# A change to a kernel

A Trainium2 kernel in raw Bass. Each change is traced through the code before it is run; then its result is given, and at the end why.

## The inputs

The reference program's inputs, by name, type and shape:

~~~text
x: float32 [8, 512, 256]
ctx_1024: float32 [8, 1601, 256]
L0_attn_past_kv: float32 [16, 16, 16]
L0_attn_W_qkv: float32 [256, 768]
L0_attn_gn_weight: float32 [16]
L0_attn_gn_bias: float32 [16]
L0_xattn_Wq: float32 [256, 256]
L0_xattn_bq: float32 [256]
L0_xattn_Wk: float32 [256, 256]
L0_xattn_bk: float32 [256]
L0_xattn_Wv: float32 [256, 256]
L0_xattn_bv: float32 [256]
L0_xattn_Wo: float32 [256, 256]
L0_xattn_bo: float32 [256]
L0_ffn_gate_w: float32 [8, 256]
L0_ffn_lb_bias: float32 [8]
L0_ffn_expert_gate_w: float32 [8, 128, 256]
L0_ffn_expert_up_w: float32 [8, 128, 256]
L0_ffn_expert_down_w: float32 [8, 256, 128]
L0_ffn_shared_gate_w: float32 [256, 256]
L0_ffn_shared_up_w: float32 [256, 256]
L0_ffn_shared_down_w: float32 [256, 256]
~~~

## The kernel

This version passes the check below. Parts that the changes do not touch are left out, as marked.

~~~python
from contextlib import ExitStack
import numpy as np
import concourse.bass as bass
from concourse import mybir
F32 = mybir.dt.float32
BF16 = mybir.dt.bfloat16
F32R = mybir.dt.float32r
ALU = mybir.AluOpType
ACT = mybir.ActivationFunctionType
AX = mybir.AxisListType
P = 128
B, T, D, H = 8, 512, 256, 16
HD = D // H
TT = T // P
KT = D // P
HT = P // HD
NT = B * TT
S = 1601
SC = -(-S // P)
EPS = 1e-5
def widths(total, step):
    return [min(step, total - i) for i in range(0, total, step)]
# ... lines 23 to 30 stand in the diff
            return ctx.enter_context(nc.sbuf_tensor(name, shape, dt))
        def sem(name):
            return ctx.enter_context(nc.semaphore(name))
        ps = ctx.enter_context(nc.psum_tensor("r_ps", [P, 8, 512], F32))
        ident = sb("r_ident", [P, P])
# ... lines 36 to 42 stand in the diff
        wqkv = sb("r_wqkv", [P, KT, 3 * D])
        w_parts = [sb(f"r_w{part}", [P, KT, 3 * D], F32R) for part in ("_rounded", "_rest")]
        past = sb("r_past", [P, KT, HD])
        gw = sb("r_gw", [P, KT])
        gb = sb("r_gb", [P, KT])
        past_bd = sb("r_past_bd", [P, KT, P])
# ... lines 49 to 55 stand in the diff
        vz = sb("r_vz", [P, TT, H // 2, 4, HD])
# ... lines 57 to 63 stand in the diff
        rmv = sb("r_rmv", [P, 2])
        rs2 = sb("r_rs2", [P, 2])
        gs2 = sb("r_gs2", [P, 2])
# ... lines 67 to 69 left out
        std = sb("r_std", [P, TT])
        rstd = sb("r_rstd", [P, TT])
        ga = sb("r_ga", [P, KT])
# ... lines 73 to 79 stand in the diff
        stats_ready, stats_filled = sem("stats_ready"), sem("stats_filled")
        affine_ready, y_ready, y_filled = sem("affine_ready"), sem("y_ready"), sem("y_filled")
        x1_ready, vz_zero = sem("x1_ready"), sem("vz_zero")
        ident_loaded = sem("ident_loaded")
# ... lines 84 to 89 stand in the diff
            sp.dma_start(x_all[:, 0:TT, :], io["x"][0].rearrange("(n p) d -> p n d", p=P)).then_inc(x_loaded, 16)
            sp.dma_start(ident[:], io["ident"]).then_inc(ident_loaded, 16)
            sp.dma_start(wqkv[:], io["wqkv"].rearrange("(k p) n -> p k n", p=P)).then_inc(rw_loaded, 16)
            for t, name in ((kscale, "kscale"), (qdecay, "qdecay"), (headmask, "headmask"),
                            (blockmask, "blockmask"), (chunkdecay, "chunkdecay"), (meanw, "meanw"),
                            (decay, "decay"), (past, "past"), (gw, "gw"), (gb, "gb")):
# ... lines 96 to 102 left out
        def _(pe):
            def v_of(c, f):
                return vz[:, c, f * HT // 2:(f + 1) * HT // 2, 0:4:3, :]
            def turn_y(b):
                pe.wait_ge(y_ready, (b + 1) * KT)
# ... lines 108 to 115 left out
            def stats(b):
                pe.wait_ge(stats_ready, b + 1)
                pe.matmul(ps[:, R_BANKS, 0:2], meanw[:], rs2[:], start=True, stop=True).then_inc(stats_filled, 1)
            def turn_rows(b, bank):
                pe.wait_ge(xn_ready, b + 1)
                for f in range(KT):
                    o = bank()
                    for t in range(TT):
                        m = pe.transpose(ps[:, o, t * P:(t + 1) * P], xn[:, t, f * P:(f + 1) * P], ident[:])
                    m.then_inc(filled, 1)
            def product(out_, lhs, rhs):
                for n, (l, r) in enumerate(SPLIT_PASSES):
                    for kk in range(KT):
                        m = pe.matmul(out_, lhs(l, kk), rhs(r, kk), start=n == 0 and kk == 0,
                                      stop=n == len(SPLIT_PASSES) - 1 and kk == KT - 1)
# ... lines 131 to 144 stand in the diff
                    for f in range(KT):
                        product(ps[:, bank(), :],
                                lambda l, kk: w_parts[l][:, kk, part * D + f * P:part * D + (f + 1) * P],
                                lambda r, kk: xnT[r][:, kk, :]).then_inc(filled, 1)
                for c in range(TT):
                    o = bank()
# ... lines 151 to 176 stand in the diff
                    for f in range(KT):
                        pe.matmul(ps[:, o, f * P:(f + 1) * P], past_bd[:, f, :], qT[:, f, c * P:(c + 1) * P],
                                  start=f == 0, stop=False, skip_group_check=True)
                        if c:
                            pe.matmul(ps[:, o, f * P:(f + 1) * P], state[:, c, f, :], qg[:, f, c * P:(c + 1) * P],
                                      start=False, stop=False, skip_group_check=True)
                    for f in range(KT):
                        for odd in range(2):
                            for pair in range(HT // 2):
                                h = f * HT + 2 * pair + odd
                                m = pe.matmul(ps[32 * pair:32 * (pair + 1), o, f * P:(f + 1) * P],
                                              vz[:, c, h // 2, 2 * odd:2 * odd + 2, :].rearrange("p x d -> p (x d)"),
                                              probs[:, c % 2, h, :], start=False,
                                              stop=f == KT - 1 and odd == 1 and pair == HT // 2 - 1,
# ... lines 191 to 197 stand in the diff
                    if c == 1 and not (isinstance(b, int) and b == 0):
                        turn_y(b - 1)
                    states(c - 1)
                    output(c - 1)
# ... lines 202 to 208 stand in the diff
            pe.wait_ge(rw_split, 1)
            pe.wait_ge(consts, 16 * NCONST)
            pe.wait_ge(past_ready, 1)
            batch(0)
            with pe.Fori(1, B - 1) as b:
                batch(b)
            batch(B - 1, last=True)
            stats(B - 1)
            turn_y(B - 1)
        @block.scalar
        def _(act):
# ... lines 220 to 247 stand in the diff
        def _(pool):
            nc.gpsimd.memset(vz[:], 0.0).then_inc(vz_zero, 1)
            pool.wait_ge(rw_rounded, 1)
# ... lines 251 to 257 stand in the diff
                                        ALU.mult).then_inc(q_decayed, 1)
            def group_norm(b):
# ... lines 260 to 266 stand in the diff
                decay_q(b)
                group_norm(b - 1)
            group_norm(B - 1)
        @block.vector
        def _(dve):
            steps = [0]
            base = [0]
            def link(ins):
                steps[0] += 1
                ins.then_inc(link_r, 1)
                dve.wait_ge(link_r, base[0] + steps[0])
            def carry_wait():
                nc.vector.memset(carrier[:], 0.0)
            def row_moments(b):
                for t in range(TT):
                    ins = nc.vector.bn_stats(bst[:, t, :], x_all[:, bass.ds(b * TT + t, 1), :].rearrange("p o d -> p (o d)"))
# ... lines 283 to 287 left out
                nc.vector.tensor_scalar(var[:], lmv[:, :, 1], EPS, None, ALU.add).then_inc(var_ready, 1)
# ... lines 289 to 291 left out
            def normalise(b, n):
                dve.wait_ge(std_ready, n)
                link(nc.vector.reciprocal(rstd[:], std[:]))
                for t in range(TT):
                    ins = nc.vector.tensor_scalar(xn[:, t, :], x_all[:, bass.ds(b * TT + t, 1), :].rearrange("p o d -> p (o d)"),
                                                  lmv[:, t, 0:1], rstd[:, t:t + 1], ALU.subtract, ALU.mult)
                ins.then_inc(xn_ready, 1)
            def second_moments(b):
                for half in range(2):
                    dve.wait_ge(y_filled, b * 2 + (half + 1))
                    xb = x_all[:, bass.ds(b * TT + 2 * half, 2), :]
                    nc.vector.tensor_tensor(xb, xb, ps[:, Y_BANKS[half], :].rearrange("p (t d) -> p t d", t=2),
                                            ALU.add).then_inc(x1_ready, 1)
# ... lines 305 to 307 left out
            def keep_second(b, n):
                out = ln2[:, bass.ts(b, TT), :]
# ... lines 310 to 317 stand in the diff
                nc.vector.scalar_tensor_tensor(out=rs2[:, 1:2], in0=rmv[:, 0:1], scalar=rmv[:, 0:1],
                                               in1=rmv[:, 1:2], op0=ALU.mult, op1=ALU.add).then_inc(stats_ready, 1)
            def batch_variance(b):
                dve.wait_ge(stats_filled, b + 1)
                link(nc.vector.tensor_copy(gs2[:], ps[:, R_BANKS, 0:2]))
                link(nc.vector.tensor_scalar(rmv[:, 0:1], gs2[:, 0:1], gs2[:, 0:1], None, ALU.mult))
                link(nc.vector.tensor_scalar(rmv[:, 1:2], gs2[:, 1:2], rmv[:, 0:1], EPS, ALU.subtract, ALU.add))
                nc.vector.tensor_copy(var[:], rmv[:, 1:2].broadcast_to([P, TT])).then_inc(var_ready, 1)
            def batch_affine(n):
                dve.wait_ge(std_ready, n)
                link(nc.vector.reciprocal(rstd[:], std[:]))
# ... lines 329 to 383 stand in the diff
                    second_moments(b - 1)
                states(0)
                output(0)
                if not first:
                    keep_second(b - 1, roots + 2)
                scores(2)
                if not last:
# ... lines 391 to 393 left out
                if not last:
                    normalise(b + 1, roots + (1 if first else 3))
                scores(3)
                states(2)
# ... lines 398 to 411 stand in the diff
            for f in range(KT):
                ins = nc.vector.scalar_tensor_tensor(out=past_bd[:, f, :].rearrange("p (h e) -> p h e", h=HT),
                                                     in0=past_h[:, f], scalar=float(D), in1=mask_h[:, f],
                                                     op0=ALU.mult, op1=ALU.mult)
            ins.then_inc(past_ready, 1)
            dve.wait_ge(vz_zero, 1)
            batch(0, 1, first=True)
            base[0], steps[0] = steps[0], 0
            before = base[0]
            with dve.Fori(1, B - 1) as b:
                base[0] = (b - 1) * R_LINKS + before
                batch(b, 3 * b - 1)
# ... lines 424 to 430 stand in the diff
            keep_second(B - 1, 3 * B)
G = 4
GH = H // G
# ... lines 434 to 436 left out
XR = NB * HD
MR = 2
ROWS = 64
# ... lines 440 to 470 left out
        for c, item in zip(chunks, items):
# ... lines 472 to 487 left out
def work_of(prev, following):
    first = [[[] for _ in range(SC)] for _ in range(G)]
# ... lines 490 to 519 left out
def drains(items, by_act):
    return sum((item[0] in BY_ACT) == by_act for item in items)
PLANS = [work_of(b > 0, b < B - 1) for b in range(B)]
# ... lines 523 to 540 left out
        self.rows = (B - 1) * TT
class CrossInputs:
    def __init__(self, nc, ctx):
        def sb(name, shape):
            return ctx.enter_context(nc.sbuf_tensor(name, shape, F32))
        def sem(name):
            return ctx.enter_context(nc.semaphore(name))
# ... lines 548 to 561 left out
def cross_attention(nc, x_all, ln2, io, given, stats):
    with ExitStack() as ctx:
        def sb(name, shape, dt=F32):
            return ctx.enter_context(nc.sbuf_tensor(name, shape, dt))
        def sem(name):
            return ctx.enter_context(nc.semaphore(name))
        ps = ctx.enter_context(nc.psum_tensor("x_ps", [P, 8, 512], F32))
# ... lines 569 to 583 left out
        probs = sb("x_probs", [P, 2 * GH, T])
# ... lines 585 to 587 left out
        xn, xnT = o_all, oT
# ... lines 589 to 596 left out
        filled, drained_v, drained_a = sem("w_filled"), sem("w_drained_v"), sem("w_drained_a")
# ... lines 598 to 608 left out
        def split(engine, ops, dst, n, count, w):
            engine.wait_ge(drained_a, count)
            whole = rest[:, n % WHOLE, 0:w]
            ops.tensor_tensor(dst(0), whole, zero[:].broadcast_to([P, w]), ALU.add).then_inc(split_step, 1)
            engine.wait_ge(split_step, n + 1)
            ops.tensor_tensor(dst(1), whole, dst(0), ALU.subtract).then_inc(split_done, 1)
            engine.wait_ge(split_done, n + 1)
        def split_q(engine, ops, b, f, i, count):
            if b:
                engine.wait_ge(q_spilled, b * 16)
            c, w = Q_COLS[i]
            split(engine, ops, lambda j: qp[:, f, j, c:c + w], b * SPLITS + f * NQ + i, count, w)
        def split_k(engine, ops, b, f, i, count):
            c, w = K_COLS[i]
            if f:
                engine.wait_ge(k_spilled[0], b * 16 + 16)
            elif b:
                engine.wait_ge(k_spilled[1], b * 16)
            else:
                engine.wait_ge(ones_loaded, 16 * 2 * G)
# ... lines 629 to 631 left out
        def _(sp):
# ... lines 633 to 639 left out
            def load_group(b, g):
# ... lines 641 to 645 left out
                for dst, src, parts in ((qst[g], q_dram, QPARTS), (kst[g], k_dram, KPARTS)):
                    for half in range(2):
                        for n, part in enumerate(parts):
                            at = half * ROWS + n * HD
                            rows = src[b, f, part, lo:lo + GH * HD, :].rearrange("(j h d) c -> h d j c", h=2, d=HD)
                            sp.dma_start(dst[at:at + HD, :, :].bitcast(F32), rows[half]).then_inc(kq_loaded[g], 16)
            def attended(b, g):
                sp.wait_ge(s_filled, GH * (b * CHUNKS + (g + 1) * SC))
            def load_shift(g, count):
                sp.wait_ge(drained_a, count)
# ... lines 656 to 672 left out
            for b in range(B):
                following = b < B - 1
                if following:
                    sp.wait_ge(drained_a, done(b - 1, ("v", SC - 1)))
                    if b == 0:
                        sp.wait_ge(drained_a, done(LEADER, ("k", KT - 1, NK - 1)))
# ... lines 679 to 695 left out
        def _(pe):
            pe.wait_ge(consts, 16 * NCONST)
            def tail(o, g, pair, half, t):
                rows = slice(half * ROWS, half * ROWS + XR)
                return pe.matmul(o[:, t * TAIL:(t + 1) * TAIL], qst[g][rows, pair, t * P:(t + 1) * P],
                                 kst[g][rows, pair, TAIL_AT:S], start=True, stop=True)
            def fill(b, n, g=0):
                item = STREAM[n]
                kind = item[0]
                if n >= W_BANKS:
                    pe.wait_ge(drained_a if STREAM[n - W_BANKS][0] in BY_ACT else drained_v, NTH[n - W_BANKS])
# ... lines 707 to 711 left out
                elif kind == "q":
                    _, f, i = item
                    pe.wait_ge(drained_a, done(b, ("xnT", 1)))
# ... lines 715 to 718 left out
                elif kind == "k":
                    _, f, i = item
# ... lines 721 to 732 left out
                elif kind == "max":
                    _, mg, pair, half, t, i = item
                    if (pair, half, t, i) == (0, 0, 0, 0):
                        pe.wait_ge(kq_loaded[mg], KQ * (1 if b < 0 else b + 1 + (mg <= g)))
                    rows = slice(half * ROWS, half * ROWS + XR)
                    m = pe.matmul(o, qst[mg][rows, pair, t * P:(t + 1) * P], kst[mg][rows, pair, i * 512:(i + 1) * 512],
                                  start=True, stop=True)
                elif kind == "tails":
                    _, mg, pair, half = item
# ... lines 742 to 747 left out
                    m0.then_inc(filled, 1)
                elif kind == "shift":
                    pe.wait_ge(drained_v, done(b, ("tails", item[1], PAIRS - 1, 1)))
# ... lines 751 to 758 left out
                elif kind == "oT":
                    pe.wait_ge(drained_v, done(b, ("norm", G - 1)))
# ... lines 761 to 763 left out
                elif kind == "wo":
                    pe.wait_ge(drained_a, done(b, ("oT", 1)))
# ... lines 766 to 770 left out
                m.then_inc(filled, 1)
# ... lines 772 to 788 left out
            def scores(b, g, c, pair):
                w = min(P, S - c * P)
                for h in (1, 0):
# ... lines 792 to 794 left out
                    rows = slice(h * ROWS, h * ROWS + XR + MR)
                    pe.matmul(ps[0:w, n % S_BANKS, :], kst[g][rows, pair, c * P:c * P + w],
                              qst[g][rows, pair, :], start=True, stop=True).then_inc(s_filled, 1)
# ... lines 798 to 809 left out
            for b in range(B):
                for g in range(G):
                    pe.wait_ge(m_loaded, MLOADS * (b * G + g + 1))
                    for c in range(SC):
                        first, pieces, second = PLANS[b][g][c]
# ... lines 815 to 827 left out
        def _(act):
            def drain(b, n, g=0):
                item = STREAM[n]
                kind = item[0]
                o = ps[:, WORK + n % W_BANKS, :]
                if kind == "q":
                    _, f, i = item
                    keep_whole(o, bq[:, f:f + 1], (b + 1) * SPLITS + f * NQ + i, Q_COLS[i][1], n)
                elif kind == "k":
                    _, f, i = item
                    keep_whole(o, bk[:, f:f + 1], (b + 1) * SPLITS + KT * NQ + f * NK + i, K_COLS[i][1], n)
                elif kind == "v":
# ... lines 840 to 843 left out
                    act.wait_ge(filled, n + 1)
                    nc.scalar.activation(v_all[0:w, c, :], o[0:w, 0:D], ACT.Copy).then_inc(drained_a, 1)
                elif kind == "xnT":
                    if b > 0:
                        act.wait_ge(drained_v, done(b, ("wo", 1)))
                    act.wait_ge(filled, n + 1)
                    nc.scalar.activation(xnT[:, item[1], :], o, ACT.Copy).then_inc(drained_a, 1)
                elif kind == "oT":
                    act.wait_ge(filled, n + 1)
                    nc.scalar.activation(oT[:, item[1], :], o, ACT.Copy).then_inc(drained_a, 1)
                elif kind == "shift":
                    if b >= 0:
                        act.wait_ge(m_loaded, (b * G + g + 1) * MLOADS)
                    act.wait_ge(filled, n + 1)
                    nc.scalar.activation(mrows[:], o[0:GH * MR, :], ACT.Copy).then_inc(drained_a, 1)
            def keep_whole(o, bias, i, w, n):
                if i >= WHOLE:
                    act.wait_ge(split_done, i - WHOLE + 1)
                act.wait_ge(filled, n + 1)
                nc.scalar.activation(rest[:, i % WHOLE, 0:w], o[:, 0:w], ACT.Identity, bias=bias).then_inc(drained_a, 1)
            def evacuate(group):
                act.wait_ge(pv_used, group * SC)
                nc.scalar.activation(ou[:], ps[:, PV, :], ACT.Copy).then_inc(pv_evac, 1)
# ... lines 867 to 871 left out
            for b in range(B):
                for g in range(G):
                    for c in range(SC):
                        w = min(P, S - c * P)
                        for pair in range(2):
                            x = b * CHUNKS + g * SC + c
                            for s in range(GH * x + 2 * pair, GH * x + 2 * pair + 2):
# ... lines 879 to 881 left out
                                nc.scalar.activation(probs[0:w, s % (2 * GH), :], ps[0:w, s % S_BANKS, :],
                                                     ACT.Exp, scale=HD ** -0.5).then_inc(exp_done, 1)
                            if c == 1 and pair == 0 and (b or g):
                                if b and g == 0:
                                    act.wait_ge(drained_v, done(b - 1, ("norm", G - 2)))
                                elif b and g == 1:
                                    act.wait_ge(drained_v, done(b, ("norm", G - 1)))
                                elif g >= 2:
                                    act.wait_ge(drained_v, done(b, ("norm", g - 2)))
# ... lines 891 to 895 left out
            act.wait_ge(drained_v, done(B - 1, ("norm", G - 2)))
# ... lines 897 to 901 left out
        def _(pool):
# ... lines 903 to 906 left out
            def place_v(g):
                for rows, lo, hi in ((P, 0, SC - 1), (S - (SC - 1) * P, SC - 1, SC)):
                    cols = slice(g * GH * HD, (g + 1) * GH * HD)
                    nc.gpsimd.tensor_tensor(
                        vst[g][0:rows, lo:hi, :, 0:HD],
                        v_all[0:rows, lo:hi, cols].rearrange("p c (j d) -> p c j d", d=HD),
                        bv[0:rows, cols].rearrange("p (j d) -> p j d", d=HD).unsqueeze(1).broadcast_to(
                            [rows, hi - lo, GH, HD]), ALU.add).then_inc(v_ready, 1)
# ... lines 915 to 944 left out
        def _(dve):
            steps = [0]
            def link(ins):
                steps[0] += 1
                ins.then_inc(link_x, 1)
                dve.wait_ge(link_x, steps[0])
# ... lines 951 to 956 left out
            def drain(b, n, g=0):
                item = STREAM[n]
                kind = item[0]
                o = ps[:, WORK + n % W_BANKS, :]
                dve.wait_ge(filled, n + 1)
                if kind == "max":
                    _, _, pair, half, t, i = item
                    nc.vector.tensor_reduce(out=mx[:, 2 * pair + half, t, i:i + 1], in_=o, axis=AX.X,
                                            op=ALU.max).then_inc(drained_v, 1)
                elif kind == "tails":
                    _, _, pair, half = item
# ... lines 968 to 1033 left out
E = 8
TOPK = 2
# ... lines 1036 to 1039 left out
HG = NG // HALVES
HTILES = NT // HALVES
CHOICES = HTILES * TOPK
LOADED = 3
BATCHES = (CHOICES + E - 1) // LOADED
XTILES = LOADED * BATCHES
# ... lines 1046 to 1057 left out
def feed_forward(nc, x_all, stats, io, out, rows):
    with ExitStack() as ctx:
        def sb(name, shape, dt=F32):
            return ctx.enter_context(nc.sbuf_tensor(name, shape, dt))
        def sem(name):
            return ctx.enter_context(nc.semaphore(name))
        ps = ctx.enter_context(nc.psum_tensor("f_ps", [P, 8, 512], F32))
        GATE, UP, SMALL, DOWN, MISC = 0, 2, 3, 4, 6
# ... lines 1066 to 1085 left out
        xnT = sb("f_xnT", [P, KT, NT * P])
        logitsT = sb("f_logitsT", [P, T])
        logits = sb("f_logits", [P, NT, E])
        score = sb("f_score", [P, NT, E])
# ... lines 1090 to 1100 left out
        index = sb("f_index", [P, NT * TOPK], mybir.dt.uint32)
# ... lines 1102 to 1167 left out
        def _(sp):
# ... lines 1169 to 1184 left out
            def store(k):
                h, i = divmod(k, BATCHES)
                sp.wait_ge(y_kept, LOADED * (k + 1))
                dst = rows.y[h][i * LOADED * P:(i + 1) * LOADED * P, :]
# ... lines 1189 to 1197 left out
        def _(pe):
# ... lines 1199 to 1352 left out
        def _(act):
            def root(n):
                act.wait_ge(var_ready, n + 1)
                nc.scalar.activation(std[:, ROOTS[n]], mv[:, ROOTS[n], 1], ACT.Sqrt).then_inc(std_ready, 1)
            def scale_rows(n):
                act.wait_ge(shift_ready, 1)
                for t in range(n * TT, (n + 1) * TT):
                    nc.scalar.activation(xn[:, t, :], x_all[:, t, :], ACT.Identity, bias=shift[:, t:t + 1],
                                         scale=rstd[:, t:t + 1]).then_inc(xn_scaled, 1)
            def keep_logitsT(h):
                act.wait_ge(logitsT_filled, h + 1)
                at_least(act, logits_filled, h)
                nc.scalar.activation(logitsT[:], ps[:, GATE, :], ACT.Copy).then_inc(logitsT_kept, 1)
            def keep_turned(n):
                for f in range(KT):
                    act.wait_ge(turned, n * KT + f + 1)
                    nc.scalar.activation(xnT[:, f, n * T:(n + 1) * T], ps[:, turn_bank(n) + f, :],
                                         ACT.Copy).then_inc(xnT_kept, 1)
            def sigmoid(h):
                act.wait_ge(logits_drained, h + 1)
                half = slice(h * HTILES, (h + 1) * HTILES)
                nc.scalar.activation(score[:, half, :], logits[:, half, :], ACT.Sigmoid).then_inc(score_ready, 1)
# ... lines 1375 to 1378 left out
            def keep_xT(q):
                act.wait_ge(xT_filled, q + 1)
                at_least(act, gu_filled, q - 1)
                nc.scalar.activation(xT[:, q % 2, :], ps[:, MISC + q % 2, 0:D], ACT.Copy).then_inc(xT_kept, 1)
# ... lines 1383 to 1386 left out
            def keep_y(q):
# ... lines 1388 to 1391 left out
                nc.scalar.activation(yt[:, k % Y_SLOTS, i, :], ps[:, DOWN + q % 2, 0:D], ACT.Copy).then_inc(y_kept, 1)
# ... lines 1393 to 1419 left out
        def _(pool):
# ... lines 1421 to 1426 left out
            def get(i):
# ... lines 1428 to 1432 left out
                nc.gpsimd.indirect_dma_start(got[:, i % G_SLOTS, :], None, rows.y[h],
                                             bass.IndirectOffsetOnAxis(index[:, i:i + 1], 0)).then_inc(
# ... lines 1435 to 1445 left out
        def _(dve):
            steps = [0]
            def link(ins):
                steps[0] += 1
                ins.then_inc(link_f, 1)
                dve.wait_ge(link_f, steps[0])
# ... lines 1452 to 1458 left out
            def guard(n):
                nc.vector.tensor_scalar(mv[:, ROOTS[n], 1], mv[:, ROOTS[n], 1], EPS, None, ALU.add).then_inc(var_ready, 1)
# ... lines 1461 to 1463 left out
            def find_shift(n):
                nc.vector.scalar_tensor_tensor(out=shift[:, ROOTS[n]], in0=mv[:, ROOTS[n], 0], scalar=-1.0,
                                               in1=rstd[:, ROOTS[n]], op0=ALU.mult, op1=ALU.mult).then_inc(shift_ready, 1)
# ... lines 1467 to 1471 left out
            def keep_logits(h):
                dve.wait_ge(logits_filled, h + 1)
                filled = ps[:, GATE + 1, :].rearrange("p (t i e) -> p i t e", t=TT, i=HG)[:, :, :, 0:E]
# ... lines 1475 to 1478 left out
            def multiply(number):
# ... lines 1480 to 1482 left out
                nc.vector.tensor_tensor(hid[:, number % 2, :], ps[:, UP, :], act_g[:, number % 2, :],
                                        ALU.mult).then_inc(hid_done, 1)
            def add_down(n):
                for half in range(2):
# ... lines 1487 to 1492 left out
                    nc.vector.tensor_tensor(xb, xb, ps[:, DOWN + half, :].rearrange("p (t d) -> p t d", t=2),
                                            ALU.add).then_inc(down_drained, 1)
# ... lines 1495 to 1557 left out
            def keep_second(h):
# ... lines 1559 to 1565 left out
                nc.vector.tensor_scalar(expert_of[:, h, :], tile_e[:], E - 1.0, float(P), ALU.min,
                                        ALU.mult).then_inc(tiles_ready, 1)
            def keep_ids(h):
# ... lines 1569 to 1571 left out
                nc.vector.scalar_tensor_tensor(out=ids[:, h, :], in0=id_parts[:, 1, :], scalar=float(P),
                                               in1=id_parts[:, 0, :], op0=ALU.mult, op1=ALU.add).then_inc(ids_ready, 1)
            def weigh_shares():
# ... lines 1575 to 1580 left out
                nc.vector.tensor_reduce(out=sums[:, E:2 * E], in_=chosen[:].rearrange("p n e -> p e n"), axis=AX.X,
                                        op=ALU.add).then_inc(sums_ready, 1)
# ... lines 1583 to 1596 left out
            def expert_multiply(q):
                dve.wait_ge(e_silu, q + 1)
                at_least(dve, eT_filled, q - 1)
                nc.vector.tensor_tensor(e_hid[:, q % 2, :], ps[:, GATE + q % 2, P:2 * P], e_act[:, q % 2, :],
                                        ALU.mult).then_inc(e_done, 1)
# ... lines 1602 to 1606 left out
            def add_got():
# ... lines 1608 to 1612 left out
                nc.vector.scalar_tensor_tensor(out=x_all[:, t, :], in0=got[:, i % G_SLOTS, :], scalar=weight[:, t, k:k + 1],
                                               in1=x_all[:, t, :], op0=ALU.mult, op1=ALU.add).then_inc(added, 1)
# ... lines 1615 to 1674 left out
def build(nc, io, out, stage=3):
    with ExitStack() as ctx:
# ... lines 1677 to 1679 left out
        rows = Rows(nc)
# ... lines 1681 to 1687 left out
        else:
            with nc.semaphore("dbg") as dbg, nc.Block() as block:
                @block.sync
                def _(sp):
                    sp.dma_start(out.rearrange("b (n p) d -> p (b n) d", p=P), x_all[:]).then_inc(dbg, 16)
                    sp.wait_ge(dbg, 16)
def shape_constants():
    f = np.float32
    gamma = (f(1.0) - f(2.0) ** (f(-5.0) - np.arange(H, dtype=f))).astype(f)
    i = np.arange(P)
    head = i // HD
    diff = i[None, :] - i[:, None]
    decay = np.where(diff[:, None, :] >= 0, gamma[None, :, None] ** np.maximum(diff, 0)[:, None, :].astype(f), 0)
    hs = head[:, None] + HT * np.arange(KT)[None, :]
    qdecay = gamma[hs][:, :, None] ** i[None, None, :].astype(f)
    kscale = np.repeat(gamma[None, :] ** (P - i)[:, None].astype(f), HD, axis=1)
    return {
        "ident": np.eye(P, dtype=f),
# ... lines 1706 to 1712 stand in the diff
        "upper": (i[:, None] < i[None, :]).astype(f),
        "tile_at": np.tile(P * np.arange(HTILES, dtype=f), (P, 1)),
        "tile_no": np.tile(np.arange(XTILES, dtype=f), (P, 1)),
        "place_no": np.tile(np.arange(P, dtype=f), (P, 1)),
        "token_no": np.arange(P, dtype=f)[:, None],
        "token_tile": np.tile(np.repeat(np.arange(HTILES, dtype=f), TOPK), (P, 1)),
        "meanw": np.full((P, P), 1.0 / P, f),
    }
STAGE = 3
def kernel(**inputs):
    import concourse.bacc as bacc
    from concourse.bass_utils import run_bass_kernel_spmd as run
    a = {k: np.asarray(v) for k, v in inputs.items()}
    def rows(v):
        return np.broadcast_to(v[None, :], (P, v.shape[0]))
# ... lines 1728 to 1760 left out
~~~

## The check

Each version is built for the chip and then run in the instruction-level simulator with its race detector on. The run must end, and the outputs must be finite and agree with the reference within bounds. A version can fail by a data race, a semaphore race, a deadlock, NaN or inf, wrong values, a read of memory that it has not written, or a refusal by the build. The simulator fills memory that was never written with NaN and refuses most reads of bytes that still belong to an earlier tile.

## Change 1, to the kernel above

~~~diff
--- before.py
+++ after.py
@@ -23,8 +23,15 @@
 R_BANKS = 6
 SPLIT_PASSES = ((1, 0), (0, 1), (0, 0))
 Y_BANKS = (7, 6)
-R_ITEMS = 36
-R_LINKS = 19
+R_ITEMS = ("q", "q", "k", "k") + ("v",) * 4 + ("score",) * 8 + ("state", "state", "out") + 2 * (
+    ("score",) * 4 + ("state", "state", "out")) + ("xnT", "xnT", "out")
+R_LAST = R_ITEMS[:-3] + R_ITEMS[-1:]
+R_BY_ACT = ("q", "k", "out")
+R_LINKS = 17
+HPAIR = 2
+def r_drains(by_act, upto=None, items=R_ITEMS):
+    return sum((kind in R_BY_ACT) == by_act for kind in items[:upto])
+R_ACT, R_VEC = r_drains(True), r_drains(False)
 def retention(nc, x_all, ln2, io, cross_inputs):
     with ExitStack() as ctx:
         def sb(name, shape, dt=F32):
@@ -36,7 +43,7 @@
         decay = sb("r_decay", [P, H, P])
         qdecay = sb("r_qdecay", [P, KT, P])
         kscale = sb("r_kscale", [P, D])
-        headmask = sb("r_headmask", [P, HT])
+        headmask = sb("r_headmask", [P, HPAIR])
         blockmask = sb("r_blockmask", [P, P])
         chunkdecay = sb("r_chunkdecay", [P, KT])
         meanw = sb("r_meanw", [P, P])
@@ -49,7 +56,7 @@
         xn = sb("r_xn", [P, TT, D])
         xnT = [sb(f"r_xnT{part}", [P, KT, T], F32R) for part in ("_rounded", "_rest")]
         qT = sb("r_qT", [P, KT, T])
-        qwide = sb("r_qwide", [P, KT, HT, T])
+        qwide = sb("r_qwide", [P, KT, HPAIR, T])
         qg = sb("r_qg", [P, KT, T])
         kT = sb("r_kT", [P, KT, T])
         kd = sb("r_kd", [P, TT, D])
@@ -57,7 +64,7 @@
         probs = sb("r_probs", [P, 2, H, P])
         state = sb("r_state", [P, TT, KT, P])
         stmp = sb("r_stmp", [P, P])
-        rT = sb("r_rT", [P, KT, T])
+        rT = sb("r_rT", [P, TT, KT, P])
         bst = sb("r_bst", [P, TT, 6])
         lmv = sb("r_lmv", [P, TT, 2])
         rbst = sb("r_rbst", [P, TT, 6])
@@ -73,7 +80,8 @@
         gbm = sb("r_gbm", [P, KT])
         y = sb("r_y", [P, KT, T])
         x_loaded, consts = sem("x_loaded"), sem("r_consts")
-        filled, drained = sem("r_filled"), sem("r_drained")
+        filled, drained_v, drained_a = sem("r_filled"), sem("r_drained_v"), sem("r_drained_a")
+        rounded, chunk_stats = sem("r_rounded"), sem("r_chunk_stats")
         var_ready, std_ready = sem("var_ready"), sem("std_ready")
         xn_ready, past_ready = sem("xn_ready"), sem("past_ready")
         q_wide, q_decayed = sem("q_wide"), sem("q_decayed")
@@ -84,6 +92,15 @@
         rw_loaded, rw_rounded, rw_split = sem("rw_loaded"), sem("rw_rounded"), sem("rw_split")
         link_r = sem("r_link")
         NCONST = 10
+        def wait_drained(engine, b, upto):
+            by_act = R_ITEMS[upto - 1] in R_BY_ACT
+            n = r_drains(by_act, upto if upto > 0 else len(R_ITEMS) + upto)
+            if upto <= 0:
+                n -= R_ACT if by_act else R_VEC
+            if by_act:
+                engine.wait_ge(drained_a, b * R_ACT + n)
+            else:
+                engine.wait_ge(drained_v, b * R_VEC + (KT + n))
         block = ctx.enter_context(nc.Block())
         @block.sync
         def _(sp):
@@ -131,14 +148,13 @@
                 return m
             def batch(b, last=False):
                 k = [0]
-                start = KT + b * R_ITEMS
                 first = isinstance(b, int) and b == 0
                 def bank():
-                    if not (first and KT + k[0] < R_BANKS):
-                        pe.wait_ge(drained, start + (k[0] - R_BANKS + 1))
+                    if not (first and k[0] < R_BANKS):
+                        wait_drained(pe, b, k[0] - R_BANKS + 1)
                     k[0] += 1
                     return (KT + k[0] - 1) % R_BANKS
-                pe.wait_ge(drained, start if first else start - 1)
+                pe.wait_ge(drained_v, b * R_VEC + KT)
                 for part in range(2):
                     if part and not first:
                         stats(b - 1)
@@ -151,26 +167,28 @@
                     product(ps[:, o, D:2 * D], lambda l, kk: xnT[l][:, kk, c * P:(c + 1) * P],
                             lambda r, kk: w_parts[r][:, kk, 2 * D:3 * D])
                     if c == 0:
-                        pe.wait_ge(drained, start + 2 * KT)
+                        pe.wait_ge(drained_a, b * R_ACT + 2 * KT)
                     for f in range(KT):
                         m = pe.transpose(ps[:, o, f * P:(f + 1) * P], kT[:, f, c * P:(c + 1) * P], ident[:])
                     m.then_inc(filled, 1)
                 def scores(c):
+                    banks = [bank() for _ in range(TT)]
                     for f in range(KT):
                         if c == 0:
-                            pe.wait_ge(q_wide, b * KT * HT + (f + 1) * HT)
-                        for half in range(2):
-                            o = bank()
-                            pe.matmul(ps[:, o, :], kT[:, f, c * P:(c + 1) * P],
-                                      qwide[:, f, 4 * half:4 * half + 4, c * P:(c + 1) * P],
-                                      start=True, stop=True).then_inc(filled, 1)
+                            pe.wait_ge(q_wide, b * KT * HPAIR + (f + 1) * HPAIR)
+                        for i, o in enumerate(banks):
+                            rows = slice(32 * i, 32 * (i + 1))
+                            m = pe.matmul(ps[:, o, f * HPAIR * P:(f + 1) * HPAIR * P], kT[rows, f, c * P:(c + 1) * P],
+                                          qwide[rows, f, :, c * P:(c + 1) * P], start=True, stop=True)
+                            if f == KT - 1:
+                                m.then_inc(filled, 1)
                 def states(c):
                     for f in range(KT):
                         o = bank()
                         pe.matmul(ps[:, o, 0:P], kd[:, c, f * P:(f + 1) * P],
                                   v_of(c, f), start=True, stop=True).then_inc(filled, 1)
                 def output(c):
-                    pe.wait_ge(drained, start + probs_item[c])
+                    pe.wait_ge(drained_v, b * R_VEC + (KT + r_drains(False, probs_item[c])))
                     if c == 1:
                         pe.wait_ge(q_decayed, b + 1)
                     o = bank()
@@ -191,7 +209,7 @@
                                               tile_position=(0, 32 * pair), skip_group_check=True)
                     m.then_inc(filled, 1)
                 probs_item = [12, 18, 25, 32]
-                pe.wait_ge(drained, start + 8)
+                pe.wait_ge(drained_v, b * R_VEC + (KT + r_drains(False, 8)))
                 scores(0)
                 for c in range(1, TT):
                     scores(c)
@@ -202,7 +220,7 @@
                 if not last:
                     turn_rows(b + 1, bank)
                 output(TT - 1)
-                assert k[0] == R_ITEMS - last * KT
+                assert k[0] == len(R_LAST if last else R_ITEMS)
             order_of_banks = iter(range(KT))
             pe.wait_ge(ident_loaded, 16)
             turn_rows(0, lambda: next(order_of_banks))
@@ -220,28 +238,52 @@
             def root(n):
                 act.wait_ge(var_ready, n)
                 nc.scalar.activation(std[:], var[:], ACT.Sqrt).then_inc(std_ready, 1)
+            def read(b, k):
+                act.wait_ge(filled, b * len(R_ITEMS) + (KT + k + 1))
+                return ps[:, (KT + k) % R_BANKS, :]
+            def keep(b, k, dst):
+                nc.scalar.activation(dst, read(b, k), ACT.Copy).then_inc(drained_a, 1)
             def widen(b, f):
-                act.wait_ge(drained, KT + b * R_ITEMS + (f + 1))
-                for h in range(HT):
-                    ins = nc.scalar.activation(qwide[:, f, h, :], qT[:, f, :], ACT.Copy, scale=headmask[:, h:h + 1])
-                    ins.then_inc(q_wide, 1)
+                act.wait_ge(drained_a, b * R_ACT + (f + 1))
+                for x in range(HPAIR):
+                    nc.scalar.activation(qwide[:, f, x, :], qT[:, f, :], ACT.Copy,
+                                         scale=headmask[:, x:x + 1]).then_inc(q_wide, 1)
+            def round_rows(b, k):
+                for f in range(KT):
+                    nc.scalar.activation(xnT[0][:, f, :], read(b, k + f), ACT.Copy).then_inc(rounded, 1)
+            def keep_out(b, k, c):
+                nc.scalar.activation(rT[:, c].rearrange("p f t -> p (f t)"), read(b, k)[:, 0:D],
+                                     ACT.Copy).then_inc(drained_a, 1)
+            def batch(b, first=False, last=False):
+                outs = [k for k, kind in enumerate(R_LAST if last else R_ITEMS) if kind == "out"]
+                keep(b, 0, qT[:, 0, :])
+                widen(b, 0)
+                keep(b, 1, qT[:, 1, :])
+                keep(b, 2, kT[:, 0, :])
+                if not first:
+                    root(3 * b)
+                widen(b, 1)
+                keep(b, 3, kT[:, 1, :])
+                if not first:
+                    root(3 * b + 1)
+                    act.wait_ge(y_ready, b * KT)
+                keep_out(b, outs[0], 0)
+                if not last:
+                    root(2 if first else 3 * b + 2)
+                keep_out(b, outs[1], 1)
+                keep_out(b, outs[2], 2)
+                if not last:
+                    round_rows(b, R_ITEMS.index("xnT"))
+                keep_out(b, outs[3], 3)
+            root(1)
             act.wait_ge(rw_loaded, 16)
             nc.scalar.activation(w_parts[0][:], wqkv[:], ACT.Copy).then_inc(rw_rounded, 1)
-            root(1)
+            round_rows(0, -KT)
             act.wait_ge(consts, 16 * NCONST)
-            widen(0, 0)
-            widen(0, 1)
-            root(2)
+            batch(0, first=True)
             with act.Fori(1, B - 1) as b:
-                widen(b, 0)
-                root(3 * b)
-                widen(b, 1)
-                root(3 * b + 1)
-                root(3 * b + 2)
-            widen(B - 1, 0)
-            root(3 * B - 3)
-            widen(B - 1, 1)
-            root(3 * B - 2)
+                batch(b)
+            batch(B - 1, last=True)
             root(3 * B - 1)
             root(3 * B)
         @block.gpsimd
@@ -251,7 +293,7 @@
             nc.gpsimd.tensor_tensor(w_parts[1][:], wqkv[:], w_parts[0][:], ALU.subtract).then_inc(rw_split, 1)
             pool.wait_ge(consts, 16 * NCONST)
             def decay_q(b):
-                pool.wait_ge(drained, KT + b * R_ITEMS + KT)
+                pool.wait_ge(drained_a, b * R_ACT + KT)
                 qd = qdecay[:].unsqueeze(2).broadcast_to([P, KT, TT, P])
                 nc.gpsimd.tensor_tensor(qg[:].rearrange("p k (c t) -> p k c t", c=TT),
                                         qT[:].rearrange("p k (c t) -> p k c t", c=TT), qd,
@@ -260,7 +302,7 @@
                 pool.wait_ge(affine_ready, b + 1)
                 nc.gpsimd.tensor_tensor(pool_carrier[:], ga[:], gbm[:], ALU.add)
                 for f in range(KT):
-                    nc.gpsimd.tensor_scalar(y[:, f, :], rT[:, f, :], ga[:, f:f + 1], gbm[:, f:f + 1],
+                    nc.gpsimd.tensor_scalar(y[:, f, :].rearrange("p (c t) -> p c t", c=TT), rT[:, :, f, :], ga[:, f:f + 1], gbm[:, f:f + 1],
                                             ALU.mult, ALU.add).then_inc(y_ready, 1)
             decay_q(0)
             with pool.Fori(1, B) as b:
@@ -310,8 +352,8 @@
                 nc.vector.tensor_copy(out[:, :, 0], lmv[:, :, 0])
                 dve.wait_ge(std_ready, n)
                 link(nc.vector.reciprocal(out[:, :, 1], std[:]))
-            def batch_moments(items):
-                dve.wait_ge(drained, items)
+            def batch_moments(chunks):
+                dve.wait_ge(chunk_stats, chunks)
                 carry_wait()
                 link(nc.vector.bn_aggr(rmv[:], rbst[:]))
                 nc.vector.tensor_copy(rs2[:, 0:1], rmv[:, 0:1])
@@ -329,55 +371,52 @@
                 link(nc.vector.tensor_scalar(ga[:], gw[:], rstd[:, 0:1], None, ALU.mult))
                 link(nc.vector.tensor_scalar(gbm[:], ga[:], gs2[:, 0:1], None, ALU.mult))
                 nc.vector.tensor_tensor(gbm[:], gb[:], gbm[:], ALU.subtract).then_inc(affine_ready, 1)
-            def keep_xnT(f, o):
-                link(nc.vector.tensor_copy(xnT[0][:, f, :], ps[:, o, :]))
+            def keep_xnT(rows, f, o):
+                dve.wait_ge(rounded, rows * KT + (f + 1))
                 nc.vector.tensor_tensor(xnT[1][:, f, :], ps[:, o, :], xnT[0][:, f, :],
-                                        ALU.subtract).then_inc(drained, 1)
+                                        ALU.subtract).then_inc(drained_v, 1)
             def batch(b, roots, first=False, last=False):
                 k = [0]
-                start = KT + b * R_ITEMS
+                items = R_LAST if last else R_ITEMS
                 def item():
-                    dve.wait_ge(filled, start + (k[0] + 1))
+                    while items[k[0]] in R_BY_ACT:
+                        k[0] += 1
+                    dve.wait_ge(filled, b * len(R_ITEMS) + (KT + k[0] + 1))
                     k[0] += 1
                     return (KT + k[0] - 1) % R_BANKS
                 if not first:
-                    batch_moments(start)
-                for dst in (qT, kT):
-                    for f in range(KT):
-                        nc.vector.tensor_copy(dst[:, f, :], ps[:, item(), :]).then_inc(drained, 1)
-                    if dst is qT and not first:
-                        batch_variance(b - 1)
+                    batch_moments(b * TT)
+                    batch_variance(b - 1)
                 for c in range(TT):
                     o = item()
                     nc.vector.tensor_tensor(kd[:, c, :], ps[:, o, 0:D], kscale[:], ALU.mult)
                     nc.vector.tensor_copy(vz[:, c, :, 0:4:3, :], ps[:, o, D:2 * D].rearrange(
-                        "p (h x d) -> p h x d", x=2, d=HD)).then_inc(drained, 1)
+                        "p (h x d) -> p h x d", x=2, d=HD)).then_inc(drained_v, 1)
                     if c == 1 and not first:
                         batch_affine(roots + 1)
                 def scores(c):
-                    for f in range(KT):
-                        for half in range(2):
-                            h = f * HT + half * 4
-                            nc.vector.tensor_tensor(probs[:, c % 2, h:h + 4, :],
-                                                    ps[:, item(), :].rearrange("p (h t) -> p h t", h=4),
-                                                    decay[:, h:h + 4, :], ALU.mult).then_inc(drained, 1)
+                    def heads(of, i):
+                        return of.rearrange("p (f i x) t -> p i f (x t)", f=KT, x=HPAIR)[:, i]
+                    for i in range(TT):
+                        nc.vector.tensor_tensor(heads(probs[:, c % 2], i), ps[:, item(), :].rearrange("p (f t) -> p f t", f=KT),
+                                                heads(decay, i), ALU.mult).then_inc(drained_v, 1)
                 def states(c):
                     for f in range(KT):
                         o = item()
                         if c == 0:
                             nc.vector.tensor_tensor(state[:, 1, f, :], ps[:, o, 0:P], blockmask[:],
-                                                    ALU.mult).then_inc(drained, 1)
+                                                    ALU.mult).then_inc(drained_v, 1)
                         else:
                             link(nc.vector.tensor_tensor(stmp[:], ps[:, o, 0:P], blockmask[:], ALU.mult))
                             nc.vector.scalar_tensor_tensor(out=state[:, c + 1, f, :], in0=state[:, c, f, :],
                                                            scalar=chunkdecay[:, f:f + 1], in1=stmp[:],
-                                                           op0=ALU.mult, op1=ALU.add).then_inc(drained, 1)
-                            dve.wait_ge(drained, start + k[0])
+                                                           op0=ALU.mult, op1=ALU.add).then_inc(drained_v, 1)
+                            dve.wait_ge(drained_v, b * R_VEC + (KT + r_drains(False, k[0])))
                 def output(c):
-                    o = item()
-                    nc.vector.tensor_copy(rT[:, :, c * P:(c + 1) * P],
-                                          ps[:, o, 0:D].rearrange("p (f t) -> p f t", f=KT))
-                    nc.vector.bn_stats(rbst[:, c, :], ps[:, o, 0:D]).then_inc(drained, 1)
+                    assert items[k[0]] == "out"
+                    k[0] += 1
+                    dve.wait_ge(drained_a, b * R_ACT + r_drains(True, k[0], items))
+                    nc.vector.bn_stats(rbst[:, c, :], rT[:, c].rearrange("p f t -> p (f t)")).then_inc(chunk_stats, 1)
                 scores(0)
                 scores(1)
                 if not first:
@@ -398,14 +437,14 @@
                 output(2)
                 if not last:
                     for f in range(KT):
-                        keep_xnT(f, item())
+                        keep_xnT(b + 1, f, item())
                 output(3)
-                assert k[0] == R_ITEMS - last * KT
+                assert k[0] == len(R_LAST if last else R_ITEMS)
             normalise_moments(0)
             normalise(0, 1)
             for f in range(KT):
                 dve.wait_ge(filled, f + 1)
-                keep_xnT(f, f)
+                keep_xnT(0, f, f)
             dve.wait_ge(consts, 16 * NCONST)
             past_h = past[:].unsqueeze(2).broadcast_to([P, KT, HT, HD])
             mask_h = blockmask[:].rearrange("p (h e) -> p h e", h=HT).unsqueeze(1).broadcast_to([P, KT, HT, HD])
@@ -424,7 +463,7 @@
             assert steps[0] == R_LINKS, steps[0]
             base[0], steps[0] = before + (B - 2) * R_LINKS, 0
             batch(B - 1, 3 * B - 4, last=True)
-            batch_moments(B * R_ITEMS)
+            batch_moments(B * TT)
             batch_variance(B - 1)
             batch_affine(3 * B - 1)
             second_moments(B - 1)
@@ -1706,7 +1745,7 @@
         "decay": decay.astype(f),
         "qdecay": qdecay.astype(f),
         "kscale": kscale.astype(f),
-        "headmask": (head[:, None] == np.arange(HT)[None, :]).astype(f),
+        "headmask": (head[:, None] % HPAIR == np.arange(HPAIR)[None, :]).astype(f),
         "blockmask": (head[:, None] == head[None, :]).astype(f),
         "chunkdecay": (gamma[hs] ** f(P)).astype(f),
         "ones": np.ones((P, P), f),
~~~

### Trace

1. Hunks in order.
   - Constants: `R_ITEMS` becomes a tuple of kinds, with `R_LAST`, `R_BY_ACT`, `R_LINKS = 17`, `HPAIR = 2` and `r_drains`.
   - Buffers: `headmask` [P,2]; `qwide` [P,2,2,T]; `rT` [P,TT,KT,P].
   - Semaphores: `drained` splits into `drained_v` and `drained_a`; `rounded` and `chunk_stats` are new; `wait_drained` is a new helper.
   - PE: new bank waits; `scores` uses 32-row slices and four banks; `output` waits on `drained_v`.
   - ACT: drains q, k and out, and rounds xnT.
   - Pool: waits on `drained_a` and reads `rT[:, :, f, :]`.
   - DVE: `batch_moments` waits on `chunk_stats`, `batch_variance` moves earlier, `keep_xnT` waits on `rounded`, `scores` uses `heads`, and `output` reads rT.
   - Host: headmask becomes parity.

2. Item list. 4 + 4 + 8 + 3 + 14 + 3 = 36. PE issues scores 0 and 1 (8..15), states 0 (16, 17), out 18, scores 2 (19..22), states 23, 24, out 25, scores 26..29, states 30, 31, out 32, xnT 33, 34, out 35. The tuple agrees. `R_LAST` has 34 entries with its final out at 33. `R_ACT` = 2+2+4 = 8 and `R_VEC` = 4+16+6+2 = 28. `probs_item` 12, 18, 25, 32 still ends after each needed state.

3. Does `wait_drained` name the right item? Item k reuses the bank of item k-6, and `upto` = k-5, so `R_ITEMS[upto-1]` is item k-6.
   - Batch 0, k=6: item 0, q, `drained_a` >= 1.
   - Middle batch, k=0: upto -5, index 30, state; n = 25-28 = -3, so the wait is 28b-1. After batch b-1 the count is 28b+2, and item 30 was the fifth state, at 28(b-1)+2+25 = 28b-1. Exact.
   - k=2: index 32, out; n = 7-8, so 8b-1. Exact.
   - k=5: out 35, 8b.
   - Last batch, k=33: index 27, score, in the shared prefix.
   - Batch 0 skips k=4 and 5, whose banks 0 and 1 held the first xnT. `pe.wait_ge(drained_v, b * R_VEC + KT)` covers both, and DVE reaches that count only after ACT's `rounded`.

4. Do ACT and DVE collide on an xnT bank? ACT `round_rows` reads the bank of xnT item f, then increments `rounded`; DVE waits `rows * KT + (f + 1)`. Startup gives 1, 2; batch 0 with rows=1 gives 3, 4. ACT's next read is the other bank. In `round_rows(0, -KT)` the filled wait is f+1 and the bank is f. xnT[0] is overwritten only after the transposes filled, which follow every product of that batch in PE's in-order matmul completion.

5. Scores on row slices. For i=0..3 the operands start at partitions 0, 32, 64, 96 with K=32, N=2*128, M=128. Tile i writes only `banks[i]`, so within one `scores` call no two row tiles share a bank; the Trainium skill's TensorE page permits these starts and notes that different row tiles run concurrently. `filled` rises four times, only at f=1; matmuls end in program order, so both halves are written. No `tile_position` is written here, whereas the output matmul gives one for partition 96. The cross-attention matmuls leave it out at row 64. Whether the builder derives 96 unaided is not printed, so a small build risk remains.

6. Head mapping. Rows 32i..32i+31 of block f hold heads 8f+2i and 8f+2i+1. Parity mask x selects 8f+2i+x. `heads` with (f i x) gives [P, 2, 256] at h = 8f+2i+x, matching the PSUM view. `qwide` counts: 4 per batch, PE waits 4b+2(f+1), ACT adds 2 per `widen`. Parsing `head[:, None] % HPAIR == ...` gives [P,2], which fits the load. `heads(decay, i)` calls `rearrange` on the buffer itself without `[:]`; other printed SBUF calls index first, yet the documented slicing form applies it to a tensor as well. A minor residue.

7. Does reserving four banks at once starve anyone? scores(0) needs items 2..5 drained: k, k by ACT, then v, v by DVE. scores(1) needs 6..9. Neither needs its own fills. scores(2) needs 13..16, and scores(3) needs 20..23; all were filled earlier.

8. Deadlock through ACT's order, batch 1. ACT keeps item 0, widens, keeps 1 and 2, then `root(3)`. DVE: `chunk_stats` >= 4 comes from batch 0's outs, then `stats_ready`. PE `stats(0)` sits before part 1, requiring only items 0 and 1, so `stats_filled` comes, `batch_variance` posts var 3, and ACT proceeds. Item 2 fills after stats. keep(b,3) brings `drained_a` to 12 and v proceeds. `batch_affine` waits std 3. `root(4)` awaits `second_moments(0)`, which follows scores 0 and 1 and turn_y; none needs a later ACT drain. `keep_out(0)` follows, and DVE `output(0)` waits on it only after `second_moments`. `root(5)` needs the moments of batch 2, whose DVE lines 391 to 393 are left out; they open with an `if not last:` body before `normalise`. If the body is that moment step, `keep_out(1)` is free before `output(1)`. Those lines are unchanged, and their place straight after scores(2) fits.

9. Overwrites. ACT writes qT and kT after batch b's fill, so PE's last reads are done; Pool's read of qT is closed by `q_decayed` before output(1). Widen's own read is guarded by `drained_a` 8b+f+1. rT: batch b's `keep_out(0)` follows `y_ready` >= 2b, and Pool's reads follow affine, itself after DVE's `bn_stats`. Pool sees ACT's rT through `drained_a`, `chunk_stats`, affine. In qg, Pool waits 8b+2, which postdates batch b's fills and hence output(3).

10. DVE same-engine dependencies. `stmp` keeps its link; state[c+1] keeps its wait, now 28b+2+r_drains. State 1 is read at item 23, whose fill needed item 17 drained. The moved `batch_variance` overwrites rmv after `stats_filled`, which follows the reader's `stats_ready`. `gs2`'s last reader in `batch_affine` is linked. var was read by the root whose `std_ready` DVE already awaited. Bank 6: the copy of gs2 precedes affine, hence turn_y.

11. Counts. Two links fall from `keep_xnT`, 19-2 = 17, and nothing else changes in links. DVE out waits: k=19 gives 5, k=36 gives 8; last batch k=34 gives 8 with `items`. `item()` skips only q and k, since every out meets `output`. Roots in the last batch: 3B-3, 3B-2, then 3B-1, 3B. ACT writing F32R by Copy matches `w_parts[0]`, and the remainder is taken from whatever was rounded.

12. Weighing. No ordering hole, cycle or wrong index was found. What is left is builder behaviour: row position 96 without `tile_position`, and `decay.rearrange`. The riskiest new access is ACT's overwrite of rT while Pool normalises the previous batch, closed by `act.wait_ge(y_ready, b * KT)`. The forecast is a pass, with a build refusal as the main alternative.

Verdict before the run: it passes the check (chance of passing: 80 in 100).

### Result

The version passed the check. It also gave the right result on a Trainium2 chip.

## Why change 1 passed

A near version failed with a data race:

~~~text
RaceCondition: Single-core race (core 0)
WRITE(r_rT) without proper synchronization with prior op READ(r_rT) which is DVE instruction #631, but this WRITE is only synchronized with DVE instructions through #629.
Prior Instruction I-1700 : DVE BNStats wait:S[r_drained_a]>=63 out=[dt.float32@r_rbst_set+18:[[24, 128], [1, 6]]] in=[dt.float32@r_rT_set+768:[[1024, 128], [1, 256]]]  update:S[r_chunk_stats]++1
Current Instruction I-1042 : ACT Activation wait:S[r_filled]>=288 out=[dt.float32@r_rT_set+768:[[1024, 128], [1, 256]]] in=[dt.float32@r_ps_set+2560:[[4096, 128], [1, 256]], 0, 1, 0] func=ActivationFunctionType.Copy  update:S[r_drained_a]++1
~~~

From that version to this one:

~~~diff
--- before.py
+++ after.py
@@ -30,6 +30,6 @@
 R_LINKS = 17
 HPAIR = 2
-def r_drains(by_act, upto=None):
-    return sum((kind in R_BY_ACT) == by_act for kind in R_ITEMS[:upto])
+def r_drains(by_act, upto=None, items=R_ITEMS):
+    return sum((kind in R_BY_ACT) == by_act for kind in items[:upto])
 R_ACT, R_VEC = r_drains(True), r_drains(False)
 def retention(nc, x_all, ln2, io, cross_inputs):
@@ -416,5 +416,5 @@
                     assert items[k[0]] == "out"
                     k[0] += 1
-                    dve.wait_ge(drained_a, b * R_ACT + r_drains(True, k[0]))
+                    dve.wait_ge(drained_a, b * R_ACT + r_drains(True, k[0], items))
                     nc.vector.bn_stats(rbst[:, c, :], rT[:, c].rearrange("p f t -> p (f t)")).then_inc(chunk_stats, 1)
                 scores(0)
~~~

It holds most narrowly at the last batch's `output(3)`. `R_LAST` drops two xnT items, so its final out is index 33 and `k[0]` is 34 there. This version waits `b * R_ACT + r_drains(True, k[0], items)`: `R_LAST[:34]` holds four q/k items and four outs, so with b = 7 the wait is 56 + 8 = 64, which is the increment of ACT's `keep_out(b, outs[3], 3)`.

The near version counted `R_ITEMS[:34]`, where index 33 is an xnT and only three outs precede it: 56 + 7 = 63. The message shows exactly this wait, `S[r_drained_a]>=63`, on the BNStats that reads chunk 3 (offset 768). The ACT write waits `filled` >= 288, that is 7·36 + 2 + 33 + 1, and reads bank 5 (offset 2560), so it is the fourth out of the last batch. Nothing ordered the two, and BNStats could read rT before the chunk arrived.

The deciding rule comes from the code and the message: where the producer increments the counter waited on and nothing else orders the two, as here, the consumer's wait must include the producer's own increment. In the other batches `k[0]` is 36 and the two counts agree at 8.

The trace in hindsight. The forecast was right. Step 11 decided it: "last batch k=34 gives 8 with `items`", against the near version's 7. Step 12 ranked another access riskier, the overwrite of rT guarded by `act.wait_ge(y_ready, b * KT)`; that guard is real, but the near version broke at the `drained_a` wait. Step 8 rested partly on left-out lines, at the moments of the next batch. Steps 5 and 6 left doubts about row 96 without `tile_position` and about `decay` passed without `[:]`. The build accepted both, and the stated chip result was right too.

To carry over. When one drain counter is split by engine and the last trip uses a shorter item list, recompute each wait at that trip from the list in use. Check that it includes the producer's own increment, not one less.
